# A change to a kernel

A Trainium2 kernel in raw Bass. Each change is traced through the code before it is run; then its result is given, and at the end why.

## The inputs

The reference program's inputs, by name, type and shape:

~~~text
x: float32 [4, 512, 256]
ctx_1024: float32 [4, 1601, 256]
mask_S2_ik0: int32 [1601]
L0_xattn_qkv_w: float32 [768, 256]
L0_xattn_proj_w: float32 [256, 256]
L0_xattn_proj_b: float32 [256]
L0_ffn_ln1_g: float32 [256]
L0_ffn_ln1_b: float32 [256]
L0_ffn_w_qkv: float32 [256, 768]
L0_ffn_b_qkv: float32 [768]
L0_ffn_w_o: float32 [256, 256]
L0_ffn_b_o: float32 [256]
L0_ffn_ln2_g: float32 [256]
L0_ffn_ln2_b: float32 [256]
L0_ffn_gate_w: float32 [256, 8]
L0_ffn_gate_b: float32 [8]
L0_ffn_W1: float32 [8, 256, 1024]
L0_ffn_b1: float32 [8, 1024]
L0_ffn_W2: float32 [8, 1024, 256]
L0_ffn_b2: float32 [8, 256]
~~~

## The kernel

This version passes the check below. Parts that the changes do not touch are left out, as marked.

~~~python
from contextlib import ExitStack
import numpy as np
import concourse.bass as bass
from concourse import mybir
P = 128
F32 = mybir.dt.float32
F32R = mybir.dt.float32r
I32 = mybir.dt.int32
U32 = mybir.dt.uint32
ALU = mybir.AluOpType
ACT = mybir.ActivationFunctionType
AX = mybir.AxisListType.X
PASSES = ((1, 0), (0, 1), (0, 0))
def xattn_moe_kernel(nc, x, ctx_in, mask, qkv_w, proj_w, proj_b, ln1_g, ln1_b, w_qkv, b_qkv, w_o, b_o,
                     ln2_g, ln2_b, gate_w, gate_b, W1, b1, W2, b2, out):
    B, S, D = x.shape
    M = ctx_in.shape[1]
    E, _, DFF = W1.shape
    DC = D // P
# ... lines 20 to 26 left out
    FT = DFF // P
    NB = B * NT
# ... lines 29 to 37 left out
    with ExitStack() as keep:
        def sb(name, shape, dt=F32, stack=keep):
            return stack.enter_context(nc.sbuf_tensor(name, shape, dt))
# ... lines 41 to 60 left out
        b1_col = sb("b1_col", [P, E * FT])
        tri = sb("before", [P, P])
        ones = sb("ones", [P, P])
        pick = sb("pick", [P, 2, NB, E])
# ... lines 65 to 67 left out
        BT = 2 * P
        BODY = 8
        NBLK = -(-(2 * NB * P // BT + E - 1) // BODY) * BODY
        sorted_in = nc.dram_tensor("sorted_in", ((NBLK + 1) * BT, D), F32).ap()
        sorted_out = nc.dram_tensor("sorted_out", (NBLK * BT, D), F32).ap()
        zeroed = keep.enter_context(nc.semaphore("zeroed"))
        ZR = (NBLK + 1) * BT // P
# ... lines 75 to 79 left out
        def semaphores(stack, names):
            made = {n: stack.enter_context(nc.semaphore(n)) for n in names.split()}
            return made, list(made.values())
# ... lines 83 to 97 left out
        with ExitStack() as st:
# ... lines 99 to 102 left out
            wg_raw = sb("wg_raw", [P, DC, E], stack=st)
            mask_i = sb("mask_i", [P, MT], I32, stack=st)
            mask_f = sb("mask_f", [P, MT], stack=st)
            b1_rows = sb("b1_rows", [E * FT, P], stack=st)
            zeros = sb("zeros", [P, ZC, D], stack=st)
            s, every = semaphores(st, "w_loaded ident_zero ident_ready w_psum w_hi w_lo raw_hi v_loaded own zero_ready tri_one")
            with nc.Block() as block:
                @block.sync
                def _(sp):
                    loads = [
                        (wq_raw[:, :, :], qkv_w.rearrange("(c p) d -> p c d", p=P)),
                        (pj_raw[:, :, :], proj_w.rearrange("(c p) d -> p c d", p=P)),
                        (b1_rows[:, :], b1.rearrange("e (f p) -> (e f) p", p=P)),
                        (wqkv_raw[:, :, :], w_qkv.rearrange("(c p) n -> p c n", p=P)),
                        (wo_raw[:, :, :], w_o.rearrange("(c p) n -> p c n", p=P)),
                        (wg_raw[:, :, :], gate_w.rearrange("(c p) e -> p c e", p=P)),
                    ]
                    for dst, src in loads:
                        sp.dma_start(dst, src).then_inc(s["w_loaded"], 16)
                    sp.wait_ge(s["zero_ready"], 1)
                    zv = sorted_in.rearrange("(p r) d -> p r d", p=P)
                    for z in range(0, ZR, ZC):
                        sp.dma_start(zv[:, z:z + ZC, :], zeros[:, :, :]).then_inc(zeroed, 16)
                    sp.wait_ge(zeroed, 16 * 5)
                    sp.wait_ge(s["w_loaded"], 16 * len(loads))
                @block.scalar
                def _(act):
                    vectors = [
# ... lines 131 to 134 left out
                        (gb_row[:, :], bcast_rows(gate_b, E)),
# ... lines 136 to 142 left out
                    for n, dst in enumerate([M_s] * DC + [WvT_s] * DC + [PT_s] * DC):
                        act.wait_ge(s["w_psum"], n + 1)
                        act.activation(dst[:, 0, n % DC, :], PS[:, n, 0:D], ACT.Copy).then_inc(s["w_hi"], 1)
                    act.wait_ge(s["w_psum"], 3 * DC + 1)
                    act.activation(b1_col[:, :], PS[:, 6, 0:E * FT], ACT.Copy)
                    act.wait_ge(s["v_loaded"], 16 * len(vectors))
                @block.gpsimd
                def _(pool):
                    pool.memset(ident[:, :], 0.0).then_inc(s["ident_zero"], 1)
                    pool.memset(ones[:, :], 1.0).then_inc(s["tri_one"], 1)
                    pool.memset(halves[:, :], -0.5)
                    for e in range(E):
                        pool.memset(iota_e[:, e:e + 1], float(e))
                    pool.wait_ge(s["ident_zero"], 1)
                    pool.affine_select(out=ident[:, :], in_=ident[:, :], compare_op=ALU.not_equal, fill=1.0,
                                       base=0, pattern=[[-1, P]], channel_multiplier=1).then_inc(s["ident_ready"], 1)
                    pool.wait_ge(s["tri_one"], 1)
                    pool.affine_select(out=tri[:, :], in_=ones[:, :], compare_op=ALU.is_gt, fill=0.0,
                                       base=0, pattern=[[1, P]], channel_multiplier=-1)
                    pool.wait_ge(s["w_loaded"], 96)
                    for dst, src in ((Wqkv_s, wqkv_raw), (Wo_s, wo_raw), (Wg_s, wg_raw)):
                        pool.tensor_copy(dst[:, 0], src[:, :, :]).then_inc(s["raw_hi"], 1)
                @block.tensor
                def _(pe):
                    pe.wait_ge(s["ident_ready"], 1)
                    pe.wait_ge(s["w_loaded"], 96)
                    for c in range(DC):
                        for k in range(DC):
                            ins = pe.matmul(PS[:, c, 0:D], wq_raw[:, k, c * P:(c + 1) * P], wq_raw[:, DC + k, :],
                                            start=k == 0, stop=k == DC - 1)
                        ins.then_inc(s["w_psum"], 1)
                    for raw, base, b0 in ((wq_raw, 2 * DC, DC), (pj_raw, 0, 2 * DC)):
                        for c in range(DC):
                            for k in range(DC):
                                ins = pe.transpose(PS[:, b0 + c, k * P:(k + 1) * P],
                                                   raw[:, base + k, c * P:(c + 1) * P], ident[:, :])
                            ins.then_inc(s["w_psum"], 1)
                    pe.transpose(PS[:, 6, 0:E * FT], b1_rows[:, :], ident[0:E * FT, 0:E * FT]).then_inc(s["w_psum"], 1)
                @block.vector
                def _(dve):
                    own = chain(dve, s["own"])
                    dve.memset(zeros[:, :, :], 0.0).then_inc(s["zero_ready"], 1)
                    for n, dst in enumerate([M_s] * DC + [WvT_s] * DC + [PT_s] * DC):
                        dve.wait_ge(s["w_hi"], n + 1)
                        dve.tensor_tensor(dst[:, 1, n % DC, :], PS[:, n, 0:D], dst[:, 0, n % DC, :].bitcast(F32),
                                          ALU.subtract)
                    for n, (dst, src) in enumerate(((Wqkv_s, wqkv_raw), (Wo_s, wo_raw), (Wg_s, wg_raw))):
                        dve.wait_ge(s["raw_hi"], n + 1)
                        dve.tensor_tensor(dst[:, 1], src[:, :, :], dst[:, 0].bitcast(F32), ALU.subtract)
                    dve.wait_ge(s["v_loaded"], 16 * 12)
                    for p, c0, c1 in ((P, 0, MT - 1), (ML, MT - 1, MT)):
                        own(dve.tensor_copy(mask_f[0:p, c0:c1], mask_i[0:p, c0:c1]))
                        dve.tensor_scalar(mask01[0:p, c0:c1], mask_f[0:p, c0:c1], 0.0, None, ALU.not_equal)
            clear(every)
        with ExitStack() as bs:
# ... lines 198 to 202 left out
            def layer_norm(dve, own, src, dst, stats_ready, rstd_ready, n):
# ... lines 204 to 209 left out
                for t in range(NT):
                    ins = dve.tensor_scalar(dst[:, t, :], src[:, t, :], mv[:, t, 0:1], rstd[:, t:t + 1],
                                            ALU.subtract, ALU.mult)
# ... lines 213 to 216 left out
            with nc.Fori(0, B) as b:
                with ExitStack() as st:
# ... lines 219 to 234 left out
                    s, every = semaphores(st, "xq_in ctx_in xr_in stats inv xn_ready own cT_ps cT_hi cT_lo cm_hi cm_lo "
                                              "xT_ps xT_hi xT_lo q_ps q_hi q_lo s_ps s_max p_ready pT_ps pT_hi pT_lo "
                                              "ac_ps ac_inv ac_hi ac_lo t_ps t_hi t_lo y_ps xr_ready pzero")
                    groups = [(g, c) for g in range(MG) for c in range(DC)]
                    xb = x[bass.ds(b, 1)].rearrange("a n d -> (a n) d")
                    cb = ctx_in[bass.ds(b, 1)].rearrange("a n d -> (a n) d")
                    with nc.Block() as block:
                        @block.sync
                        def _(sp):
                            sp.dma_start(xq[:, :, :], xb.rearrange("(t p) d -> p t d", p=P)).then_inc(s["xq_in"], 16)
                            sp.dma_start(cn[:, 0:MT - 1, :], cb[0:(MT - 1) * P, :].rearrange("(t p) d -> p t d", p=P))\
                                .then_inc(s["ctx_in"], 16)
                            sp.dma_start(cn[0:ML, MT - 1, :], cb[(MT - 1) * P:M, :]).then_inc(s["ctx_in"], 16)
                            sp.dma_start(xr[:, :, :].rearrange("p (c r) d -> p c r d", r=2),
                                         xb.rearrange("(c p r) d -> p c r d", p=P, r=2)).then_inc(s["xr_in"], 16)
                            sp.wait_ge(s["xr_in"], 16)
                        @block.gpsimd
                        def _(pool):
                            inverse_root(pool, s["stats"], s["inv"], 1)
                            pool.wait_ge(s["ctx_in"], 32)
                            for t in range(MT):
                                m = mrows(t)
                                pool.tensor_scalar(cm[0:m, 0, t, :], cn[0:m, t, :], mask01[0:m, t:t + 1], None,
                                                   ALU.mult).then_inc(s["cm_hi"], 1)
                            pool.wait_ge(s["xr_in"], 16)
                            for t in range(NT):
                                pool.tensor_tensor(xr[:, t, :], xr[:, t, :], pb_row[:, :], ALU.add).then_inc(s["xr_ready"], 1)
                        @block.tensor
                        def _(pe):
# ... lines 264 to 274 left out
                            for c in range(DC):
# ... lines 276 to 278 left out
                                ins.then_inc(s["xT_ps"], 1)
                            pe.wait_ge(s["xT_lo"], DC)
# ... lines 281 to 332 left out
                            for r in range(2):
                                pe.wait_ge(s["t_lo"], r + 1)
                                for c in range(DC):
                                    product(pe, PS[:, 2 * r + c, 0:D],
                                            lambda a, k: WvT_s[:, a, k, c * P:(c + 1) * P],
                                            lambda a, k: tT[:, a, r, k * D:(k + 1) * D], DC).then_inc(s["y_ps"], 1)
                        @block.scalar
                        def _(act):
                            def round_off(src, dst, ready, n, done):
                                act.wait_ge(ready, n)
                                act.activation(dst, src, ACT.Copy).then_inc(done, 1)
# ... lines 344 to 346 left out
                            for c in range(DC):
                                round_off(bank(4 + c), xnT[:, 0, c, :], s["xT_ps"], c + 1, s["xT_hi"])
                            for c in range(DC):
                                round_off(bank(6 + c), qT[:, 0, c, :], s["q_ps"], c + 1, s["q_hi"])
                            def exp(t):
# ... lines 352 to 354 left out
                                act.activation(pr[:, :], PS[:, 0:MG, :].rearrange("p g n -> p (g n)")[:, 0:M],
                                               ACT.Exp, bias=nb[:, t:t + 1], scale=XSCALE,
                                               accum_out=rs[:, t:t + 1]).then_inc(s["p_ready"], 1)
                            exp(0)
                            for t in range(NT):
# ... lines 360 to 372 left out
                                act.activation(ac[:, 0, t, :], PS[:, 6 + t % 2, 0:D], ACT.Copy,
# ... lines 374 to 376 left out
                        @block.vector
                        def _(dve):
# ... lines 379 to 383 left out
                            def remainder(src, hi, lo, ready, n, done):
                                dve.wait_ge(ready, n)
                                dve.tensor_tensor(lo, src, hi.bitcast(F32), ALU.subtract).then_inc(done, 1)
# ... lines 387 to 391 left out
                            for c in range(DC):
                                remainder(bank(4 + c), xnT[:, 0, c, :], xnT[:, 1, c, :], s["xT_hi"], c + 1, s["xT_lo"])
# ... lines 394 to 402 left out
                            for t in range(MT):
                                m = mrows(t)
                                dve.wait_ge(s["cm_hi"], t + 1)
                                dve.scalar_tensor_tensor(out=cm[0:m, 1, t, :], in0=cn[0:m, t, :],
                                                         scalar=mask01[0:m, t:t + 1],
                                                         in1=cm[0:m, 0, t, :].bitcast(F32), op0=ALU.mult,
                                                         op1=ALU.subtract).then_inc(s["cm_lo"], 1)
                            for t in range(NT):
# ... lines 411 to 423 left out
                                dve.scalar_tensor_tensor(out=ac[:, 1, t, :], in0=PS[:, 6 + t % 2, 0:D],
                                                         scalar=ri[:, t:t + 1], in1=ac[:, 0, t, :].bitcast(F32),
                                                         op0=ALU.mult, op1=ALU.subtract).then_inc(s["ac_lo"], 1)
# ... lines 427 to 430 left out
                            for r in range(2):
                                for c in range(DC):
                                    dve.wait_ge(s["y_ps"], 2 * r + c + 1)
                                    dve.tensor_tensor(x1[:, 2 * c + r, :], PS[:, 2 * r + c, 0:D], xr[:, 2 * c + r, :],
                                                      ALU.add)
                    clear(every)
                with ExitStack() as st:
# ... lines 438 to 455 left out
                    lg = sb("logits", [P, NT, E], stack=st)
# ... lines 457 to 464 left out
                    wa = sb("w_first", [P, NT, E], stack=st)
                    wb = sb("w_second", [P, NT, E], stack=st)
                    wT = sb("w_t", [E, S], stack=st)
                    s, every = semaphores(st, "stats inv hn_ready own hT_ps h32_ready hT_hi hT_lo qk_ps qk_hi qk_lo v_ps v_ready "
# ... lines 469 to 477 left out
                    with nc.Block() as block:
                        @block.sync
                        def _(sp):
# ... lines 481 to 500 left out
                            sp.dma_start(h_rows[bass.ds(b * S, S), :].rearrange("(t p) d -> p t d", p=P), hn[:, :, :])\
                                .then_inc(s["stored"], 16)
                            sp.wait_ge(s["base_ready"], NT)
                            sp.dma_start(base_rows[bass.ds(b * S, S), :].rearrange("(t p) d -> p t d", p=P), x2[:, :, :])\
                                .then_inc(s["stored"], 16)
                            sp.wait_ge(s["stored"], 32)
                        @block.gpsimd
                        def _(pool):
                            pool.memset(Ks[:, :, :].bitcast(F32), 1.0).then_inc(s["ones_ready"], 1)
                            inverse_root(pool, s["stats"], s["inv"], 1)
                            pool.memset(va[:, :, :, DK:32], 1.0)
                            inverse_root(pool, s["stats"], s["inv"], 2)
                            pool.wait_ge(s["h0_ready"], 1)
                            for t in range(NT):
                                pool.tensor_tensor(h0[:, t, :], h0[:, t, :], bo_row[:, :], ALU.add).then_inc(s["h0b"], 1)
                            inverse_root(pool, s["stats"], s["inv"], 3)
                        @block.tensor
                        def _(pe):
                            def turn(src, b0, done):
                                for c in range(DC):
# ... lines 521 to 523 left out
                                    ins.then_inc(done, 1)
# ... lines 525 to 588 left out
                            for t in range(NT):
                                ins = product(pe, PS[:, 6, t * E:(t + 1) * E], lambda a, k: hT[:, a, k, t * P:(t + 1) * P],
# ... lines 591 to 593 left out
                            for t in range(NT):
                                ins = pe.transpose(PS[0:E, 7, t * P:(t + 1) * P], wa[:, t, :], ident[:, :])
# ... lines 596 to 600 left out
                        @block.scalar
                        def _(act):
                            def affine(b0, g, c, ready, n):
                                act.wait_ge(ready, n)
                                act.activation(h32[:, c, :], bank(b0 + c), ACT.Identity, bias=cols[:, g + 1, c:c + 1],
                                               scale=cols[:, g, c:c + 1]).then_inc(s["h32_ready"], 1)
                                act.wait_ge(s["h32_ready"], (g // 2) * DC + c + 1)
                                act.activation(hT[:, 0, c, :], h32[:, c, :], ACT.Copy).then_inc(s["hT_hi"], 1)
                            for c in range(DC):
                                affine(0, 0, c, s["hT_ps"], c + 1)
                            for n in range(2 * DC):
                                act.wait_ge(s["qk_ps"], n + 1)
                                act.activation(qk[:, 0, n, :], bank(2 + n), ACT.Identity, bias=bqk_col[:, n:n + 1])\
                                    .then_inc(s["qk_hi"], 1)
                            def keep_o(g):
                                act.wait_ge(s["pv_done"], NT * (g + 1))
                                act.activation(oT[:, g, :], bank(6), ACT.Copy).then_inc(s["oT_ready"], 1)
                            def round_max(g):
                                act.wait_ge(s["m_ps"], g + 1)
                                act.activation(m2[:, g, 0, :], PS[0:4, 7, :], ACT.Copy, scale=-1.0).then_inc(s["m_hi"], 1)
# ... lines 621 to 633 left out
                            for c in range(DC):
                                act.wait_ge(s["oS_ps"], c + 1)
                                act.activation(oS[:, 0, c, :], bank(4 + c), ACT.Copy).then_inc(s["oS_hi"], 1)
# ... lines 637 to 641 left out
                            act.activation(wT[:, :], PS[0:E, 7, :], ACT.Copy).then_inc(s["wT_ready"], 1)
                        @block.vector
                        def _(dve):
# ... lines 645 to 649 left out
                            def h_lo(n, c):
                                dve.wait_ge(s["hT_hi"], n)
                                dve.tensor_tensor(hT[:, 1, c, :], h32[:, c, :], hT[:, 0, c, :].bitcast(F32), ALU.subtract)\
# ... lines 653 to 655 left out
                            for n in range(2 * DC):
                                dve.wait_ge(s["qk_hi"], n + 1)
                                dve.scalar_tensor_tensor(out=qk[:, 1, n, :], in0=bank(2 + n), scalar=bqk_col[:, n:n + 1],
                                                         in1=qk[:, 0, n, :].bitcast(F32), op0=ALU.add,
                                                         op1=ALU.subtract).then_inc(s["qk_lo"], 1)
# ... lines 661 to 666 left out
                            def max_lo(g):
                                dve.wait_ge(s["m_hi"], g + 1)
                                dve.scalar_tensor_tensor(out=m2[:, g, 1, :], in0=PS[0:4, 7, :], scalar=-1.0,
                                                         in1=m2[:, g, 0, :].bitcast(F32), op0=ALU.mult,
                                                         op1=ALU.subtract).then_inc(s["m_lo"], 1)
# ... lines 672 to 685 left out
                            for c in range(DC):
                                dve.wait_ge(s["oS_hi"], c + 1)
                                dve.tensor_tensor(oS[:, 1, c, :], bank(4 + c), oS[:, 0, c, :].bitcast(F32), ALU.subtract)\
# ... lines 689 to 700 left out
                            for t in range(NT):
                                own(dve.tensor_tensor(lg[:, t, :], PS[:, 6, t * E:(t + 1) * E], gb_row[:, :], ALU.add))
# ... lines 703 to 705 left out
                            dve.tensor_tensor(dd[:, :], top[:, :, 1], top[:, :, 0], ALU.subtract).then_inc(s["d_ready"], 1)
# ... lines 707 to 713 left out
                                own(dve.tensor_scalar(wb[:, t, :], iota_e[:, :], tf[:, t, 1:2], w2c[:, t:t + 1],
                                                      ALU.is_equal, ALU.mult))
                            own(dve.tensor_tensor(wa[:, :, :], wa[:, :, :], wb[:, :, :], ALU.add))
                            dve.engine_nop().then_inc(s["w_ready"], 1)
                            for k, w in enumerate((w1c, w2c)):
                                dve.tensor_copy(gate[:, k, bass.ds(b * NT, NT)], w[:, :])
                                for t in range(NT):
                                    own(dve.tensor_scalar(wb[:, t, :], iota_e[:, :], tf[:, t, k:k + 1], None, ALU.is_equal))
                                own(dve.tensor_copy(pick[:, k, bass.ds(b * NT, NT), :], wb[:, :, :]))
                            for t in range(NT):
                                dve.wait_ge(s["bias_ps"], t + 1)
                                dve.tensor_tensor(x2[:, t, :], PS[:, t, 0:D], x2[:, t, :], ALU.add)\
                                    .then_inc(s["base_ready"], 1)
# ... lines 727 to 733 stand in the diff
                tot = sb("tile_totals", [P, NB, E], stack=st)
                pos = sb("position", [P, NB, E], stack=st)
                run = sb("tiles_before", [P, NB + 1, E], stack=st)
# ... lines 737 to 754 stand in the diff
                        pool.wait_ge(s["slot_ready"], 1)
                        for t in range(NB):
                            for k in range(2):
# ... lines 758 to 763 stand in the diff
                        pe.wait_ge(s["picked_ready"], 1)
                        flat = both[:, :, :].rearrange("p t e -> p (t e)")
                        pe.matmul(PS[:, 0, 0:NB * E], tri[:, :], flat, start=True, stop=True)
                        pe.matmul(PS[:, 1, 0:NB * E], ones[:, :], flat, start=True, stop=True).then_inc(s["rank_ps"], 1)
                    @block.vector
                    def _(dve):
                        own = chain(dve, s["own"])
                        dve.tensor_tensor(both[:, :, :], pick[:, 0], pick[:, 1], ALU.add).then_inc(s["picked_ready"], 1)
                        own(dve.memset(run[:, 0, :], 0.0))
                        dve.wait_ge(s["rank_ps"], 1)
                        own(dve.tensor_copy(tot[:, :, :].rearrange("p t e -> p (t e)"), PS[:, 1, 0:NB * E]))
                        for t in range(NB):
                            own(dve.tensor_tensor(run[:, t + 1, :], run[:, t, :], tot[:, t, :], ALU.add))
                        own(dve.tensor_scalar(nblk[:, :], run[:, NB, :], 0.0, None, ALU.is_gt))
                        for j in range(1, NB * P // BT):
                            own(dve.scalar_tensor_tensor(out=nblk[:, :], in0=run[:, NB, :], scalar=float(j * BT),
                                                         in1=nblk[:, :], op0=ALU.is_gt, op1=ALU.add))
                        own(dve.tensor_copy(end[:, 0:1], nblk[:, 0:1]))
                        for e in range(1, E):
                            own(dve.tensor_tensor(end[:, e:e + 1], end[:, e - 1:e], nblk[:, e:e + 1], ALU.add))
                        own(dve.tensor_tensor(beg[:, :], end[:, :], nblk[:, :], ALU.subtract))
                        own(dve.tensor_scalar(beg[:, :], beg[:, :], float(BT), None, ALU.mult))
                        own(dve.tensor_tensor(pos[:, :, :].rearrange("p t e -> p (t e)"), PS[:, 0, 0:NB * E],
                                              run[:, 0:NB, :].rearrange("p t e -> p (t e)"), ALU.add))
                        own(dve.tensor_tensor(pos[:, :, :], pos[:, :, :], beg[:, :].unsqueeze(1).to_broadcast([P, NB, E]),
                                              ALU.add))
                        for k in range(2):
                            own(dve.tensor_tensor(sl[:, k], pos[:, :, :], pick[:, k], ALU.mult))
                            own(dve.tensor_reduce(sf[:, k, :], sl[:, k], AX, ALU.add))
                        dve.tensor_copy(slot[:, :, :], sf[:, :, :]).then_inc(s["slot_ready"], 1)
                        dve.wait_ge(s["num_ready"], 1)
                        own(dve.tensor_scalar(eb[:, :], num[:, :], end[:, 0:1], None, ALU.is_ge))
# ... lines 796 to 809 stand in the diff
                RING = 3
                hid = sb("hid", [P, RING, BT], stack=st)
                hs = sb("hid_s", [P, RING, 2, BT], F32R, stack=st)
# ... lines 813 to 863 stand in the diff
                        @block.sync
                        def _(sp):
                            def store(k):
                                sp.wait_ge(s["y_ready"], TT * (k + 1))
                                sp.dma_start(sorted_out[bass.ds((it * BODY + k) * BT, BT), :]
                                             .rearrange("(t p) d -> p t d", p=P), ys[:, k % 2]).then_inc(s["y_stored"], 16)
                            for k in range(BODY):
# ... lines 871 to 892 stand in the diff
                                if k:
                                    pe.wait_ge(s["x_in"], 16 * k)
                                    pe.wait_ge(s["x32_ready"], DC * k)
                                for c in range(DC):
                                    for t in range(TT):
                                        ins = pe.transpose(PS[:, 7, c * BT + t * P:c * BT + (t + 1) * P],
                                                           xs[:, k % 2, t, c * P:(c + 1) * P], ident[:, :])
                                ins.then_inc(s["xT_ps"], 1)
                            def hidden(u):
                                k, f = u // FT, u % FT
                                if f == 0:
                                    pe.wait_ge(s["xT_lo"], DC * (k + 1))
                                    if k:
                                        pe.wait_ge(s["w1_lo"], 4 * k)
                                        pe.wait_ge(s["w2_lo"], k)
                                if u >= RING:
                                    pe.wait_ge(s["hid_ready"], u - RING + 1)
                                product(pe, PS[:, u % RING, 0:BT], lambda a, c: w1s[:, k % 2, a, c, f * P:(f + 1) * P],
                                        lambda a, c: xT[:, k % 2, a, c, :], DC).then_inc(s["hid_ps"], 1)
                            def outputs(u):
                                k, f = u // FT, u % FT
                                pe.wait_ge(s["hid_lo"], u + 1)
                                if f == 0 and k >= 2:
                                    pe.wait_ge(s["y_ready"], TT * (k - 1))
                                for t in range(TT):
                                    for n, (a, c) in enumerate(PASSES):
                                        ins = pe.matmul(PS[:, 3 + 2 * (k % 2) + t, 0:D], hs[:, u % RING, a, t * P:(t + 1) * P],
                                                        w2s[:, k % 2, c, f, :], start=f == 0 and n == 0,
                                                        stop=f == FT - 1 and n == 2)
                                ins.then_inc(s["used"], 1)
                            turn(0)
# ... lines 924 to 930 stand in the diff
                        @block.scalar
                        def _(act):
                            def x_high(k, c):
                                act.wait_ge(s["xT_ps"], k + 1)
                                if k:
                                    act.wait_ge(s["xT_lo"], DC * (k - 1) + c + 1)
                                act.activation(x32[:, c, :], PS[:, 7, c * BT:(c + 1) * BT], ACT.Identity,
                                               bias=cols[:, 3, c:c + 1], scale=cols[:, 2, c:c + 1])\
                                    .then_inc(s["x32_ready"], 1)
                                act.wait_ge(s["x32_ready"], DC * k + c + 1)
                                if k >= 2:
                                    act.wait_ge(s["used"], (k - 1) * FT)
                                act.activation(xT[:, k % 2, 0, c, :], x32[:, c, :], ACT.Copy).then_inc(s["xT_hi"], 1)
                            for c in range(DC):
                                x_high(0, c)
                            for u in range(BODY * FT):
                                k, f = u // FT, u % FT
                                act.wait_ge(s["hid_ps"], u + 1)
# ... lines 949 to 967 stand in the diff
                                dve.wait_ge(s["xT_hi"], DC * k + c + 1)
                                dve.tensor_tensor(xT[:, k % 2, 1, c, :], x32[:, c, :], xT[:, k % 2, 0, c, :].bitcast(F32),
                                                  ALU.subtract).then_inc(s["xT_lo"], 1)
                            def keep_y(k):
                                dve.wait_ge(s["used"], (k + 1) * FT)
                                if k >= 2:
                                    dve.wait_ge(s["y_stored"], 16 * (k - 1))
                                for t in range(TT):
                                    dve.tensor_copy(ys[:, k % 2, t, :], PS[:, 3 + 2 * (k % 2) + t, 0:D])\
                                        .then_inc(s["y_ready"], 1)
                            for c in range(DC):
                                x_low(0, c)
                            for u in range(BODY * FT):
                                k, f = u // FT, u % FT
                                dve.wait_ge(s["hid_hi"], u + 1)
                                dve.tensor_tensor(hs[:, u % RING, 1, :], hid[:, u % RING, :],
# ... lines 984 to 993 stand in the diff
                base = sb("base", [P, NB, D], stack=st)
                yg = sb("expert_rows", [P, NB, 2, D], stack=st)
                s, every = semaphores(st, "base_in own stored out_ready")
                got = [st.enter_context(nc.semaphore(f"rows_in_{t}")) for t in range(NB)]
                ov = out.rearrange("b (c p r) d -> p (b c) r d", p=P, r=2)
                with nc.Block() as block:
                    @block.sync
                    def _(sp):
                        sp.dma_start(base[:, :, :], base_rows.rearrange("(t p) d -> p t d", p=P)).then_inc(s["base_in"], 16)
                        for t in range(0, NB, 2):
                            sp.wait_ge(s["out_ready"], t + 2)
                            sp.dma_start(ov[:, t // 2], base[:, t:t + 2, :]).then_inc(s["stored"], 16)
                        sp.wait_ge(s["stored"], 16 * NB // 2)
                    @block.gpsimd
                    def _(pool):
                        for t in range(NB):
                            for k in range(2):
                                pool.indirect_dma_start(
                                    out=yg[:, t, k, :], out_offset=None, in_=sorted_out[:, :],
                                    in_offset=bass.IndirectOffsetOnAxis(ap=slot[:, k, t:t + 1], axis=0))\
                                    .then_inc(got[t], 16)
                    @block.vector
                    def _(dve):
                        own = chain(dve, s["own"])
                        dve.wait_ge(s["base_in"], 16)
                        for t in range(NB):
                            dve.wait_ge(got[t], 32)
                            own(dve.scalar_tensor_tensor(out=base[:, t, :], in0=yg[:, t, 0, :], scalar=gate[:, 0, t:t + 1],
                                                         in1=base[:, t, :], op0=ALU.mult, op1=ALU.add))
                            dve.scalar_tensor_tensor(out=base[:, t, :], in0=yg[:, t, 1, :], scalar=gate[:, 1, t:t + 1],
                                                     in1=base[:, t, :], op0=ALU.mult, op1=ALU.add).then_inc(s["out_ready"], 1)
# ... lines 1025 to 1042 left out
~~~

## The check

Each version is built for the chip and then run in the instruction-level simulator with its race detector on. The run must end, and the outputs must be finite and agree with the reference within bounds. A version can fail by a data race, a semaphore race, a deadlock, NaN or inf, wrong values, a read of memory that it has not written, or a refusal by the build. The simulator fills memory that was never written with NaN and refuses most reads of bytes that still belong to an earlier tile.

## Change 1, to the kernel above

~~~diff
--- before.py
+++ after.py
@@ -727,7 +727,35 @@
                     clear(every)
         with ExitStack() as est:
             slot = sb("slot", [P, 2, NB], U32, stack=est)
-            block_expert = sb("block_expert", [P, NBLK + 1], I32, stack=est)
+            block_expert = sb("block_expert", [P, NBLK + 2], I32, stack=est)
+            w1r = sb("w1_raw", [P, 2, DC, DFF], stack=est)
+            w2r = sb("w2_raw", [P, 2, FT, D], stack=est)
+            w1s = sb("w1_s", [P, 2, 2, DC, DFF], F32R, stack=est)
+            w2s = sb("w2_s", [P, 2, 2, FT, D], F32R, stack=est)
+            b1c = sb("b1_now", [P, 4, FT], stack=est)
+            TT = BT // P
+            PIECE = DC * DFF // 4
+            def expert_of(sp, j):
+                return sp.value_load(block_expert[0:1, bass.ds(j, 1)], min_val=0, max_val=E - 1)
+            def load_weights(sp, e, k, w_in):
+                sp.dma_start(w1r[:, k % 2], W1[bass.ds(e, 1)].rearrange("a (c p) f -> p (a c) f", p=P)).then_inc(w_in, 16)
+                sp.dma_start(w2r[:, k % 2], W2[bass.ds(e, 1)].rearrange("a (c p) d -> p (a c) d", p=P)).then_inc(w_in, 16)
+                sp.dma_start(b1c[:, k % 4, :], b1_col[:, bass.ds(e * FT, FT)]).then_inc(w_in, 16)
+            def piece(ap, i, n=4):
+                size = DC * DFF // n
+                return ap.rearrange("p c f -> p (c f)")[:, i * size:(i + 1) * size]
+            def w1_high(act, k, i, done):
+                act.activation(piece(w1s[:, k % 2, 0], i), piece(w1r[:, k % 2], i), ACT.Copy).then_inc(done, 1)
+            def w1_low(dve, k, i, ready, n, done):
+                dve.wait_ge(ready, n)
+                dve.tensor_tensor(piece(w1s[:, k % 2, 1], i), piece(w1r[:, k % 2], i),
+                                  piece(w1s[:, k % 2, 0], i).bitcast(F32), ALU.subtract).then_inc(done, 1)
+            def w2_high(dve, k, i, done):
+                dve.tensor_copy(piece(w2s[:, k % 2, 0], i, 2), piece(w2r[:, k % 2], i, 2)).then_inc(done, 1)
+            def w2_low(pool, k, ready, n, done):
+                pool.wait_ge(ready, n)
+                pool.tensor_tensor(w2s[:, k % 2, 1], w2r[:, k % 2], w2s[:, k % 2, 0].bitcast(F32), ALU.subtract)\
+                    .then_inc(done, 1)
             with ExitStack() as st:
                 hx = sb("h_all", [P, NB, D], stack=st)
                 both = sb("picked", [P, NB, E], stack=st)
@@ -737,18 +765,28 @@
                 nblk = sb("blocks_of", [P, E], stack=st)
                 end = sb("block_end", [P, E], stack=st)
                 beg = sb("first_row", [P, E], stack=st)
-                num = sb("block_number", [P, NBLK + 1], stack=st)
-                eb = sb("expert_of", [P, NBLK + 1], stack=st)
+                num = sb("block_number", [P, NBLK + 2], stack=st)
+                eb = sb("expert_of", [P, NBLK + 2], stack=st)
                 sl = sb("slot_terms", [P, 2, NB, E], stack=st)
                 sf = sb("slot_f", [P, 2, NB], stack=st)
-                s, every = semaphores(st, "h_in own picked_ready rank_ps num_ready slot_ready scattered")
+                s, every = semaphores(st, "h_in own picked_ready rank_ps num_ready slot_ready scattered "
+                                          "expert_ready w_in0 w_in1 w1_hi w1_lo w2_hi w2_lo")
                 with nc.Block() as block:
                     @block.sync
                     def _(sp):
                         sp.dma_start(hx[:, :, :], h_rows.rearrange("(t p) d -> p t d", p=P)).then_inc(s["h_in"], 16)
+                        sp.wait_ge(s["expert_ready"], 1)
+                        load_weights(sp, expert_of(sp, 0), 0, s["w_in0"])
+                        load_weights(sp, expert_of(sp, 1), 1, s["w_in1"])
+                        sp.wait_ge(s["w_in1"], 48)
+                    @block.scalar
+                    def _(act):
+                        act.wait_ge(s["w_in0"], 48)
+                        for i in range(4):
+                            w1_high(act, 0, i, s["w1_hi"])
                     @block.gpsimd
                     def _(pool):
-                        for j in range(NBLK + 1):
+                        for j in range(NBLK + 2):
                             ins = pool.memset(num[:, j:j + 1], float(j))
                         ins.then_inc(s["num_ready"], 1)
                         pool.wait_ge(s["h_in"], 16)
@@ -758,6 +796,7 @@
                                 pool.indirect_dma_start(
                                     out=sorted_in[:, :], out_offset=bass.IndirectOffsetOnAxis(ap=slot[:, k, t:t + 1], axis=0),
                                     in_=hx[:, t, :], in_offset=None).then_inc(s["scattered"], 16)
+                        w2_low(pool, 0, s["w2_hi"], 2, s["w2_lo"])
                         pool.wait_ge(s["scattered"], 32 * NB)
                     @block.tensor
                     def _(pe):
@@ -796,14 +835,14 @@
                         for e in range(1, E - 1):
                             own(dve.scalar_tensor_tensor(out=eb[:, :], in0=num[:, :], scalar=end[:, e:e + 1],
                                                          in1=eb[:, :], op0=ALU.is_ge, op1=ALU.add))
-                        dve.tensor_copy(block_expert[:, :], eb[:, :])
+                        dve.tensor_copy(block_expert[:, :], eb[:, :]).then_inc(s["expert_ready"], 1)
+                        dve.wait_ge(s["w_in0"], 48)
+                        for i in range(2):
+                            w2_high(dve, 0, i, s["w2_hi"])
+                        for i in range(4):
+                            w1_low(dve, 0, i, s["w1_hi"], i + 1, s["w1_lo"])
                 clear(every)
             with ExitStack() as st:
-                w1r = sb("w1_raw", [P, DC, DFF], stack=st)
-                w2r = sb("w2_raw", [P, FT, D], stack=st)
-                w1s = sb("w1_s", [P, 2, 2, DC, DFF], F32R, stack=st)
-                w2s = sb("w2_s", [P, 2, 2, FT, D], F32R, stack=st)
-                b1c = sb("b1_now", [P, 2, FT], stack=st)
                 xs = sb("sorted_x", [P, 2, BT // P, D], stack=st)
                 x32 = sb("sorted_x_t32", [P, DC, BT], stack=st)
                 xT = sb("sorted_x_t", [P, 2, 2, DC, BT], F32R, stack=st)
@@ -813,51 +852,14 @@
                 ys = sb("sorted_y", [P, 2, BT // P, D], stack=st)
                 s, every = semaphores(st, "w_in x_in w1_hi w1_lo w2_hi w2_lo xT_ps x32_ready xT_hi xT_lo hid_ps hid_ready "
                                           "hid_hi hid_lo used y_ps y_ready y_stored")
-                TT = BT // P
-                PIECE = DC * DFF // 4
-                def expert_of(sp, j):
-                    return sp.value_load(block_expert[0:1, bass.ds(j, 1)], min_val=0, max_val=E - 1)
-                def load_weights(sp, e, buf):
-                    sp.dma_start(w1r[:, :, :], W1[bass.ds(e, 1)].rearrange("a (c p) f -> p (a c) f", p=P))\
-                        .then_inc(s["w_in"], 16)
-                    sp.dma_start(w2r[:, :, :], W2[bass.ds(e, 1)].rearrange("a (c p) d -> p (a c) d", p=P))\
-                        .then_inc(s["w_in"], 16)
-                    sp.dma_start(b1c[:, buf, :], b1_col[:, bass.ds(e * FT, FT)]).then_inc(s["w_in"], 16)
                 def load_x(sp, j, buf):
                     sp.dma_start(xs[:, buf], sorted_in[bass.ds(j * BT, BT), :].rearrange("(t p) d -> p t d", p=P))\
                         .then_inc(s["x_in"], 16)
-                def piece(ap, i):
-                    return ap.rearrange("p c f -> p (c f)")[:, i * PIECE:(i + 1) * PIECE]
-                def w1_high(act, buf, i):
-                    act.activation(piece(w1s[:, buf, 0], i), piece(w1r[:, :, :], i), ACT.Copy).then_inc(s["w1_hi"], 1)
-                def w1_low(dve, buf, i, n):
-                    dve.wait_ge(s["w1_hi"], n)
-                    dve.tensor_tensor(piece(w1s[:, buf, 1], i), piece(w1r[:, :, :], i),
-                                      piece(w1s[:, buf, 0], i).bitcast(F32), ALU.subtract).then_inc(s["w1_lo"], 1)
-                def w2_split(pool, buf, n):
-                    pool.wait_ge(s["w_in"], 48 * n)
-                    pool.tensor_copy(w2s[:, buf, 0], w2r[:, :, :]).then_inc(s["w2_hi"], 1)
-                    pool.wait_ge(s["w2_hi"], n)
-                    pool.tensor_tensor(w2s[:, buf, 1], w2r[:, :, :], w2s[:, buf, 0].bitcast(F32), ALU.subtract)\
-                        .then_inc(s["w2_lo"], 1)
                 with nc.Block() as block:
                     @block.sync
                     def _(sp):
-                        load_weights(sp, expert_of(sp, 0), 0)
                         load_x(sp, 0, 0)
                         sp.wait_ge(s["x_in"], 16)
-                    @block.gpsimd
-                    def _(pool):
-                        w2_split(pool, 0, 1)
-                    @block.scalar
-                    def _(act):
-                        act.wait_ge(s["w_in"], 48)
-                        for i in range(4):
-                            w1_high(act, 0, i)
-                    @block.vector
-                    def _(dve):
-                        for i in range(4):
-                            w1_low(dve, 0, i, i + 1)
                 clear(every)
                 with nc.Fori(0, NBLK // BODY) as it:
                     with nc.Block() as block:
@@ -871,22 +873,20 @@
                                 if k:
                                     sp.wait_ge(s["w1_lo"], 4 * k)
                                     sp.wait_ge(s["w2_lo"], k)
-                                    sp.wait_ge(s["used"], k * FT)
-                                load_weights(sp, expert_of(sp, it * BODY + k + 1), (k + 1) % 2)
+                                load_weights(sp, expert_of(sp, it * BODY + k + 2), k + 2, s["w_in"])
                                 if k:
                                     sp.wait_ge(s["xT_ps"], k)
                                 load_x(sp, it * BODY + k + 1, (k + 1) % 2)
                                 if k:
                                     store(k - 1)
                             store(BODY - 1)
+                            sp.wait_ge(s["w_in"], 48 * BODY)
                             sp.wait_ge(s["x_in"], 16 * BODY)
                             sp.wait_ge(s["y_stored"], 16 * BODY)
                         @block.gpsimd
                         def _(pool):
                             for k in range(BODY):
-                                if k:
-                                    pool.wait_ge(s["used"], k * FT)
-                                w2_split(pool, (k + 1) % 2, k + 1)
+                                w2_low(pool, k + 1, s["w2_hi"], 2 * (k + 1), s["w2_lo"])
                         @block.tensor
                         def _(pe):
                             def turn(k):
@@ -924,7 +924,7 @@
                             for u in range(BODY * FT + 2):
                                 if u < BODY * FT:
                                     hidden(u)
-                                    if u % FT == 3 and u // FT + 1 < BODY:
+                                    if u % FT == 1 and u // FT + 1 < BODY:
                                         turn(u // FT + 1)
                                 if u >= 2:
                                     outputs(u - 2)
@@ -949,19 +949,18 @@
                                 if u >= RING:
                                     act.wait_ge(s["hid_lo"], u - RING + 1)
                                 act.activation(hid[:, u % RING, :], PS[:, u % RING, 0:BT], ACT.Relu,
-                                               bias=b1c[:, k % 2, f:f + 1]).then_inc(s["hid_ready"], 1)
+                                               bias=b1c[:, k % 4, f:f + 1]).then_inc(s["hid_ready"], 1)
                                 if u >= RING:
                                     act.wait_ge(s["used"], u - RING + 1)
                                 act.wait_ge(s["hid_ready"], u + 1)
                                 act.activation(hs[:, u % RING, 0, :], hid[:, u % RING, :], ACT.Copy).then_inc(s["hid_hi"], 1)
                                 if 2 <= f < 6:
-                                    if f == 2:
-                                        act.wait_ge(s["w_in"], 48 * (k + 1))
-                                        if k:
-                                            act.wait_ge(s["used"], k * FT)
-                                    w1_high(act, (k + 1) % 2, f - 2)
-                                if f >= 6 and k + 1 < BODY:
-                                    x_high(k + 1, f - 6)
+                                    if f == 2 and k:
+                                        act.wait_ge(s["w_in"], 48 * k)
+                                        act.wait_ge(s["used"], k * FT)
+                                    w1_high(act, k + 1, f - 2, s["w1_hi"])
+                                if 4 <= f < 6 and k + 1 < BODY:
+                                    x_high(k + 1, f - 4)
                         @block.vector
                         def _(dve):
                             def x_low(k, c):
@@ -984,10 +983,15 @@
                                                   hs[:, u % RING, 0, :].bitcast(F32), ALU.subtract).then_inc(s["hid_lo"], 1)
                                 if f == 2 and k:
                                     keep_y(k - 1)
+                                if 2 <= f < 4:
+                                    if f == 2 and k:
+                                        dve.wait_ge(s["w_in"], 48 * k)
+                                        dve.wait_ge(s["used"], k * FT)
+                                    w2_high(dve, k + 1, f - 2, s["w2_hi"])
                                 if 2 <= f < 6:
-                                    w1_low(dve, (k + 1) % 2, f - 2, 4 * k + f - 1)
-                                if f >= 6 and k + 1 < BODY:
-                                    x_low(k + 1, f - 6)
+                                    w1_low(dve, k + 1, f - 2, s["w1_hi"], 4 * k + f - 1, s["w1_lo"])
+                                if 5 <= f < 7 and k + 1 < BODY:
+                                    x_low(k + 1, f - 5)
                             keep_y(BODY - 1)
                     clear(every)
             with ExitStack() as st:
~~~

### Trace

1. Hunks in order.
- `block_expert`, `num`, `eb`: NBLK+2 columns.
- `w1r`, `w2r` (now two slots), `w1s`, `w2s`, `b1c` (four slots) and the helpers move to `est`.
- First block: adds `expert_ready w_in0 w_in1 w1_hi w1_lo w2_hi w2_lo`, two weight loads on sync, block 0's split on act, dve and pool.
- Second block: only `load_x`.
- Loop sync: drops `used`, loads block k+2, adds a final `w_in` wait.
- Loop pool: only `w2_low`.
- PE: `turn` at `u % FT == 1`.
- Act: `b1c[k % 4]`, new `w_in` condition, `x_high` at f 4, 5.
- DVE: `w2_high` at f 2, 3, `x_low` at f 5, 6.

2. Sizes. `2 <= f < 6` followed by f - 6 for DC=2 gives FT=8, DFF=1024, D=256. `zeroed` waits for 5 stores of ZC rows; ZR = 2(NBLK+1) with NBLK a multiple of 8 fits NBLK=24, hence probably NB=16, E=8. The weight group costs 16+16+32+32 KiB, about 96 KiB. Beside it stand `base` 16 and `yg` 32 KiB in the last stage, about 144 KiB. Lines 41 to 60 of `keep` are left out, so no total can be formed; about 64 KiB remains under 208, and the visible persistent weights do not look that large.

3. Does the last index stay inside? `it * BODY + k + 2` peaks at 16+7+2 = 25, and the columns are 0..25. `num` is filled to NBLK+1 before `num_ready`. `eb` sums E-1 comparisons, so it is at most 7, as `max_val=E - 1` demands. In bounds and written.

4. First block. DVE copies `block_expert` and raises `expert_ready`; sync waits for 1 before `value_load`. Loads 0 and 1 use separate semaphores. Act and dve wait `w_in0` 48; pool waits `w2_hi` 2, which follows dve's wait. `w1_low` waits `w1_hi` i+1. Could pool block dve? Pool raises `num_ready` first and needs `slot_ready`, which dve raises before waiting for `num_ready`. No cycle. Sync waits `w_in1` 48, so slot 1 is complete before the block ends.

5. New operands: `tensor_copy` on DVE from F32 SBUF to F32R SBUF. `piece(..., 2)` has 1024 of 2048 elements on both sides. Both operands are in SBUF, and the remainder reads the stored high part, whatever its rounding. The builder's treatment of F32R on a copy is not printed; other DVE instructions here write F32R.

6. Raw slots. Load index k writes `w1r[:, k % 2]`, holding raw block k. Its readers are `w1_high(k)`, `w1_low(k)`, `w2_high(k)`, `w2_low(k)` in trip k-1. Sync waits `w1_lo` 4k and `w2_lo` k; low pieces follow high pieces. k=1: 4 and 1; k=4: 16 and 4; k=7: 28 and 7. At k=0 the readers ran in the previous block or body. The overwrite is ordered.

7. Bias slots. Load k writes `b1c[(k+2) % 4]`, last read for block k-2. `w1_lo` 4k implies act reached trip k-1, f=5. Trip k reads bytes from load k-2; act waited `w_in` 48(k-1) in trip k-1. Trips 0 and 1 read slots 0 and 1, filled by setup or by the previous body's k=6 and 7 (8%4=0, 9%4=1), closed by `sp.wait_ge(s["w_in"], 48 * BODY)`.

8. Split buffers. In trip k, writes to slot (k+1)%2 must follow PE's use for block k-1. Act and DVE wait `used` 8k. Pool waits `w2_hi` 2(k+1), raised after DVE's wait. At k=1 that is 8, at k=7 56. PE reads block k only after `w1_lo` 4k and `w2_lo` k.

9. Is `load_x` still protected after `used` left sync? Index k writes `xs[(k+1)%2]`, read by `turn(k-1)`; `xT_ps` k covers it. Could wait `x_in` 16k be met partly by index k? Sync passed `w1_lo` 4k, from DVE at trip k-1, f=5. That needed `hid_hi`, hence `hidden` of f=5, issued by PE after `turn(k)` at f=1 passed `x_in` 16k. So x loads do not overlap.

10. Same question for `w_in`. Load k-1 brings the total to 48k; act and DVE wait 48k only in trip k. Load k is issued after `w1_lo` 4k, whose engines had waited just 48(k-1). `store(k-2)` needs `y_ready` 2(k-1), raised before DVE's wait of trip k-1. At k=2: no `w_in` wait shows that load 1 has landed when load 2 starts, and by count alone the wait for 96 in trip 2 could be fed by both. The Trainium skill's DMA page warns that two DMAs in flight on one semaphore may satisfy such a wait early. On hardware this is a weakness if the two loads can be in flight together.

11. Would the check report it? All six DMAs are issued by sync. For comparison, `keep_y(k)` waits `y_stored` 16(k-1) while `store(k-1)`, issued after `keep_y(k-1)` had waited only for 16(k-2), may fly beside `store(k-2)`. That overlap has the same form on the same issuing queue and stands in the version that passes. This does not make step 10 sound, but is evidence that the detector orders completions of one queue. The split `w_in0`/`w_in1` and `got[t]` argue mildly the other way. It stays open as a risk.

12. Earlier transpose. `turn(k+1)` at u=8k+1 overwrites bank 7 after `x32_ready` 2(k+1), raised by `x_high(k)` in trip k-1. Its `x_in` 16(k+1) needs sync's trip k, which requires `w1_lo` 4k, `w2_lo` k and `y_ready` 2(k-1), all from trip k-1. `outputs(8k-1)`, queued behind it, feeds `used` 8k. Nothing sync needs depends on that output before the x load. For k=0, x load 0 waits for nothing. No cycle.

13. `x_high(k+1)` at f=4, 5 waits `xT_ps` k+2, `xT_lo` for old `x32`, and `used` 8k for k>=1, covering readers of `xT[(k+1)%2]`. At k=0 the prior body is finished. `x_low` at f=5, 6 waits `xT_hi` 2(k+1)+c+1; act raises those at f=4, 5 without waiting for DVE beyond f=5's ring. `hidden(8(k+1))` gets `xT_lo` 2(k+2) after f=6. Trip 7 skips both.

14. Ring waits at f=2: act's ring wait asks for `used` 8k before it raises `hid_hi` 8k+3, and PE reaches `outputs(8k-1)` with `hid_lo` 8k from DVE's earlier trip. DVE's `keep_y(k-1)` waits for the same value. Progress holds through the last trip.

15. Weighing: buffers, indices and waits are consistent, and no certain fault is met. The riskiest access is the conversion of raw block k+1 after `wait_ge(s["w_in"], 48 * k)` with a second load in flight; that line closes it only if completions from sync's queue are taken in order. The forecast is a pass, with a semaphore race as the main alternative.

Verdict before the run: it passes the check (chance of passing: 66 in 100).

### Result

The version failed with a semaphore race.

~~~text
SemaphoreRace: DVE (I-4822) waits for semaphore $223 y_stored >= 96, which can be met by SP (I-2989) (incremented it to 96) and also by SP (I-3029) (incremented it to 112): on hardware the wait may pass after either.
~~~

## Trying a fix

`keep_y(7)` waits `y_stored` 96, six stores. `store(5)` brings the count to 96 and `store(6)` to 112. `store(6)` needs only `y_ready` 14 from `keep_y(6)`, which waited 80, so both may fly together. Their engines finish independently, so early increments of `store(6)` can replace late ones of `store(5)`. Before the change, splitting raw weights in trip 7 waited `w_in` 384; that load was queued behind `store(5)`, which likely proved the store finished. Act and DVE now wait `w_in` 48 * 7, from a load queued ahead of `store(5)`; this sets the race off. The `w_in` waits also count transfers that share one semaphore. Repair must give each in-flight slot its own count. Parity semaphores do so for both, without restoring the removed early weight wait.

~~~diff
--- before.py
+++ after.py
@@ -851,6 +851,6 @@
                 hs = sb("hid_s", [P, RING, 2, BT], F32R, stack=st)
                 ys = sb("sorted_y", [P, 2, BT // P, D], stack=st)
-                s, every = semaphores(st, "w_in x_in w1_hi w1_lo w2_hi w2_lo xT_ps x32_ready xT_hi xT_lo hid_ps hid_ready "
-                                          "hid_hi hid_lo used y_ps y_ready y_stored")
+                s, every = semaphores(st, "w_in0 w_in1 x_in w1_hi w1_lo w2_hi w2_lo xT_ps x32_ready xT_hi xT_lo hid_ps hid_ready "
+                                          "hid_hi hid_lo used y_ps y_ready y_stored0 y_stored1")
                 def load_x(sp, j, buf):
                     sp.dma_start(xs[:, buf], sorted_in[bass.ds(j * BT, BT), :].rearrange("(t p) d -> p t d", p=P))\
@@ -869,10 +869,11 @@
                                 sp.wait_ge(s["y_ready"], TT * (k + 1))
                                 sp.dma_start(sorted_out[bass.ds((it * BODY + k) * BT, BT), :]
-                                             .rearrange("(t p) d -> p t d", p=P), ys[:, k % 2]).then_inc(s["y_stored"], 16)
+                                             .rearrange("(t p) d -> p t d", p=P), ys[:, k % 2])\
+                                    .then_inc(s[f"y_stored{k % 2}"], 16)
                             for k in range(BODY):
                                 if k:
                                     sp.wait_ge(s["w1_lo"], 4 * k)
                                     sp.wait_ge(s["w2_lo"], k)
-                                load_weights(sp, expert_of(sp, it * BODY + k + 2), k + 2, s["w_in"])
+                                load_weights(sp, expert_of(sp, it * BODY + k + 2), k + 2, s[f"w_in{k % 2}"])
                                 if k:
                                     sp.wait_ge(s["xT_ps"], k)
@@ -881,7 +882,9 @@
                                     store(k - 1)
                             store(BODY - 1)
-                            sp.wait_ge(s["w_in"], 48 * BODY)
+                            for q in range(2):
+                                sp.wait_ge(s[f"w_in{q}"], 48 * (BODY // 2))
                             sp.wait_ge(s["x_in"], 16 * BODY)
-                            sp.wait_ge(s["y_stored"], 16 * BODY)
+                            for q in range(2):
+                                sp.wait_ge(s[f"y_stored{q}"], 16 * (BODY // 2))
                         @block.gpsimd
                         def _(pool):
@@ -957,5 +960,5 @@
                                 if 2 <= f < 6:
                                     if f == 2 and k:
-                                        act.wait_ge(s["w_in"], 48 * k)
+                                        act.wait_ge(s[f"w_in{(k - 1) % 2}"], 48 * ((k + 1) // 2))
                                         act.wait_ge(s["used"], k * FT)
                                     w1_high(act, k + 1, f - 2, s["w1_hi"])
@@ -971,5 +974,5 @@
                                 dve.wait_ge(s["used"], (k + 1) * FT)
                                 if k >= 2:
-                                    dve.wait_ge(s["y_stored"], 16 * (k - 1))
+                                    dve.wait_ge(s[f"y_stored{k % 2}"], 16 * (k // 2))
                                 for t in range(TT):
                                     dve.tensor_copy(ys[:, k % 2, t, :], PS[:, 3 + 2 * (k % 2) + t, 0:D])\
@@ -986,5 +989,5 @@
                                 if 2 <= f < 4:
                                     if f == 2 and k:
-                                        dve.wait_ge(s["w_in"], 48 * k)
+                                        dve.wait_ge(s[f"w_in{(k - 1) % 2}"], 48 * ((k + 1) // 2))
                                         dve.wait_ge(s["used"], k * FT)
                                     w2_high(dve, k + 1, f - 2, s["w2_hi"])
~~~

`keep_y(7)` now waits `y_stored1` 48 from stores 1, 3 and 5; store 7 follows that wait through `y_ready`. Trip 7 waits `w_in0` 192 from loads 0, 2, 4 and 6. In earlier trips the next load of that parity follows `w1_lo`, hence both waits. Each parity ends at 64 or 192. Two added semaphores and a hidden race or numeric fault are the remaining risks; the checked counts make a pass likely. Chance of passing: 86 in 100.

The patched version passed the check.

The run confirms that parity counts for `y_stored` and `w_in` pass together; no chip ran the patched version. The `w_in` hunk was not run alone, so its need is unproven. The patch cures the fault and keeps the overlap of the stores and the deeper prefetch. "needs only `y_ready` 14" is false: sync also waits `w1_lo` 28, `w2_lo` 7 and `xT_ps` 7. "Repair must" is false too: a wait before the later store would do.

## Why change 1 failed

Where the waiting engine does not already know the counted DMAs complete, another DMA's increment that the wait did not count is safe only when it is ordered after the wait, or after the increments that the wait counted; this rule is settled from the tools' source. `store(6)` is ordered after neither.

Before the change, act's and pool's trip-7 waits covered a load issued after `store(5)`, and DVE's `w1_low` followed act. Earlier trips keep a later witness: `turn(k+1)` waits for the `x_in` load of sync's trip k, issued after `store(k-2)`; `turn(8)` does not exist. That the checker accepts such queue evidence is likely, inferred from its silence on the earlier waits.

The Trainium skill's DMA page denies completion order within a queue and warns of two DMAs sharing a semaphore. On a chip `keep_y(7)` could overwrite `ys[:, 1]` while `store(5)` reads it (not run). The old protection rested on how packets spread: within one ring a later write follows an earlier read, but nothing is ordered across engines.

The trace in hindsight. Step 11 went wrong. It found the exact overlap, then dismissed it because it "stands in the version that passes", and took that as "evidence that the detector orders completions of one queue". It did not ask what else in the old code witnessed each store. Comparing the removed `act.wait_ge(s["w_in"], 48 * (k + 1))` with `48 * k` at k=7, together with the last `x_in` wait, 112 in `turn(7)`, whose load also precedes `store(5)`, shows that nothing after `store(5)` on sync's queue is waited for before `keep_y(7)`. Step 14 treated `keep_y` only for progress and never followed the final call at the loop's end. Step 15's "no certain fault" rested on this.

Step 10's concern about the shared `w_in` rested on the DMA page's warning of two DMAs in flight, and the message does not name it. Before each such wait `turn(k)` had seen an `x_in` load issued after load k-1, which likely kept the checker silent. The patched version does not rely on that: each parity of load has its own semaphore, and the next load on a parity follows the conversion waits through `w1_lo`.

To carry over. When a prefetch moves further ahead and its wait drops by one trip, recheck every other shared DMA semaphore on that issuing queue, the last trip included, for what still shows the earlier transfer complete. Give each in-flight slot its own semaphore, or order the later transfer after the wait or after the transfers that the wait counts, since queue order is no completion order.
